# Graph network layers: GAT with GRU, GCN and top-p attention diffusion

A Trainium2 kernel in raw Bass, and a series of changes to it. Each change is traced through the code, then its result is given.

The 2708 nodes are padded to 22 tiles of 128 rows, and each layer is a block with one instruction stream per engine. `pipelined` issues the first steps singly, runs pairs of steps in a `Fori`, and finishes singly, while two buffers alternate by parity and counting semaphores (`reuse`, `moved`, `Chain`) order the engines. `diffusion_step` works on 11 pairs of tiles: ScalarE accumulates the moments `sl` and `sq`, Pool's `guess` turns them into a starting threshold, and ScalarE exponentiates the logits in `E`. VectorE then searches a top-p threshold per row in `search_round`, verifies it against `target`, and falls back to `exact_thresholds` and `split_ties` under a `dve.If`. In the same pipeline TensorE multiplies the masked probabilities of the previous pair.

## The inputs

The reference program's inputs, by name, type and shape:

~~~text
x: float32 [2708, 256]
adj: float32 [2708, 2708]
L0_gnn_W: float32 [256, 256]
L0_gnn_a: float32 [512, 1]
L0_gnn_w_ih: float32 [768, 256]
L0_gnn_w_hh: float32 [768, 256]
L0_gnn_b_ih: float32 [768]
L0_gnn_b_hh: float32 [768]
L1_gnn_W: float32 [256, 256]
L2_gnn_W1: float32 [64, 256]
L2_gnn_W2: float32 [64, 64]
L2_gnn_W3: float32 [64, 256]
L2_gnn_U1: float32 [2, 256, 256]
L2_gnn_U2: float32 [2, 256, 256]
L2_gnn_ln_g: float32 [256]
L2_gnn_ln_b: float32 [256]
L3_gnn_W1: float32 [256, 32]
L3_gnn_W2: float32 [32, 256, 256]
L3_gnn_b: float32 [32, 256]
~~~

## The kernel

This version passes the check below. Parts that the changes do not touch are left out, as marked.

~~~python
import concourse.bass as bass
from concourse import mybir
from contextlib import ExitStack
F32 = mybir.dt.float32
F16 = mybir.dt.float16
BF16 = mybir.dt.bfloat16
F8 = mybir.dt.float8e4
I32 = mybir.dt.int32
ALU = mybir.AluOpType
ACT = mybir.ActivationFunctionType
AX = mybir.AxisListType
N, D = 2708, 256
T = -(-N // 128)
NP = T * 128
DA = 64
K3 = 32
BANK = 512
CB = BANK // 128
CHUNKS = [(b, min(CB, T - b)) for b in range(0, T, CB)]
NCH = len(CHUNKS)
LCH = [(c, min(BANK, N - c)) for c in range(0, N, BANK)]
NL = len(LCH)
SH = 1024.0
SP = 8192.0
SX = 8.0
SW = 4096.0
EPS = 1e-5
TOP_P = 0.9
SLOPE = 0.2
LOWEST = 0x38000000
Z90 = 1.2815516
PLAIN, ROUNDS, MORE = 3, 6, 3
BITS = 27
W3C = K3 * D // BANK
def pipelined(eng, stages, count=T):
    deepest = max(lag for lag, _ in stages)
    first = deepest + deepest % 2 + 2
    pairs = (count - first) // 2
    def step(s):
        for lag, f in stages:
            if 0 <= s - lag < count:
                f(s - lag, (s - lag) % 2)
    for s in range(first):
        step(s)
    with eng.Fori(0, pairs, 1) as i:
        for u in range(2):
            for lag, f in stages:
                f(i * 2 + (first + u - lag), (first + u - lag) % 2)
    for s in range(first + 2 * pairs, count + deepest):
        step(s)
class Chain:
    def __init__(self, eng, sem, base=0):
        self.eng, self.sem, self.base, self.n = eng, sem, base, 0
# ... lines 54 to 57 left out
def reuse(eng, sem, t, per=1, buffers=2):
    if not (isinstance(t, int) and t < buffers):
        eng.wait_ge(sem, t * per + (1 - buffers) * per)
def moved(eng, sem, t, k):
    eng.wait_ge(sem[k], t * 8 + (16 - 8 * k))
# ... lines 63 to 65 left out
def cols(a, t, width=D, off=0, n=None):
    return a[:, bass.ds(t * width + off, n or width)]
# ... lines 68 to 71 left out
class Core:
    def __init__(self, nc, ctx):
        self.nc = nc
        sb = self.sb = lambda name, shape, dt=F32, c=ctx: c.enter_context(nc.sbuf_tensor(name, shape, dt))
# ... lines 76 to 84 left out
        self.bank = [ctx.enter_context(nc.psum_tensor(f"bank{b}", [128, BANK], F32)) for b in range(8)]
        self.fences = {e: ctx.enter_context(nc.semaphore(n)) for n, e in
                       (("act_fence", nc.scalar), ("pe_fence", nc.tensor), ("dve_fence", nc.vector),
                        ("pool_fence", nc.gpsimd))}
    def fence(self, eng):
        eng.sem_inc(self.fences[eng], 1)
def constants(core, x):
    nc = core.nc
    with nc.cleanup_on_exit(), ExitStack() as ctx:
        x_loaded = nc.alloc_semaphore("x_loaded")
        zeroed = nc.alloc_semaphore("zeroed")
        block = ctx.enter_context(nc.Block())
        @block.sync
        def _(sp):
            sp.dma_start(core.X[:].rearrange("p (t f) -> p t f", t=T),
                         x.rearrange("(t p) f -> p t f", p=128)).then_inc(x_loaded, 16)
            sp.wait_ge(x_loaded, 16)
        @block.gpsimd
        def _(pool):
            pool.memset(core.idf[:], 0.0).then_inc(zeroed, 1)
            pool.memset(core.idh[:], 0.0).then_inc(zeroed, 1)
            pool.memset(core.onesh[:], 1.0)
            pool.wait_ge(zeroed, 2)
            for m in (core.idf, core.idh):
                pool.affine_select(out=m[:], in_=m[:], compare_op=ALU.not_equal, fill=1.0, base=0,
                                   pattern=[[-1, 128]], channel_multiplier=1)
def rsqrt_vector(dve, root_ready, chain, v, r, root, a, b):
    dve.wait_ge(root_ready, 1)
    c = Chain(dve, chain)
    c(dve.reciprocal(a[:], root[:]))
    c(dve.tensor_tensor(b[:], a[:], a[:], ALU.mult))
# ... lines 116 to 118 left out
def layernorm(core, name, src, relu=True, parts=False, scale_rows=None, affine=None, x_kept=None):
    nc, X, H, HL = core.nc, core.X, core.H, core.HL
    with nc.cleanup_on_exit(), ExitStack() as ctx:
        sem = {k: nc.alloc_semaphore(f"{name}_{k}")
# ... lines 123 to 129 left out
        if affine:
            gb = [sb(n, [128, D]) for n in ("g", "b")]
        block = ctx.enter_context(nc.Block())
        if affine:
            @block.sync
            def _(sp):
                for a, dram in zip(gb, affine):
                    sp.dma_start(a[:], dram.partition_broadcast(128)).then_inc(sem["affine_loaded"], 16)
                sp.dma_start(X[:].rearrange("p (t f) -> p t f", t=T),
                             x_kept.rearrange("(t p) f -> p t f", p=128)).then_inc(sem["affine_loaded"], 16)
        @block.vector
        def _(dve):
            def statistics(t, k):
                dve.bn_stats(stats[:, k, :], cols(src, t)).then_inc(sem["stats_done"], 1)
                dve.wait_ge(sem["stats_done"], t + 1)
                core.fence(dve)
                dve.bn_aggr(mv2[:, k, :], stats[:, k, :]).then_inc(sem["aggregated"], 1)
                dve.wait_ge(sem["aggregated"], t * 2 + 1)
# ... lines 148 to 167 left out
            def scale_and_add(t, k):
                dve.wait_ge(sem["rows_done"], t + 1)
                c = Chain(dve, sem["affine_steps"], t * 2)
                c(dve.tensor_tensor(cols(H, t), cols(H, t), gb[0][:], ALU.mult))
                c(dve.tensor_tensor(cols(H, t), cols(H, t), gb[1][:], ALU.add))
                dve.tensor_tensor(cols(X, t), cols(X, t), cols(H, t), ALU.add)
            if affine:
# ... lines 175 to 179 left out
        def _(act):
            act.wait_ge(sem["var_ready"], 1)
            act.activation(root[:], ve[:], ACT.Sqrt).then_inc(sem["root_ready"], 1)
            act.wait_ge(sem["scales_ready"], 1)
            def rows(t, k):
                act.activation(cols(H, t), cols(src, t), ACT.Relu if relu else ACT.Identity,
                               bias=cols(nmr, t, 1), scale=cols(rstd, t, 1)).then_inc(sem["rows_done"], 1)
            def high(t, k):
                act.wait_ge(sem["scaled"], t + 1)
                core.fence(act)
                act.activation(hi(HL, t), u[k][:], ACT.Copy).then_inc(sem["hi_done"], 1)
            pipelined(act, [(0, rows), (1, high)] if parts else [(0, rows)])
# ... lines 192 to 206 left out
def attention_features(core, HLw, S, dB, dpB, dmin, W, a):
    nc, HL, idh = core.nc, core.HL, core.idh
    xt_bank, wh_bank = core.bank[0:2], core.bank[2:4]
    with nc.cleanup_on_exit(), ExitStack() as ctx:
        sem = lambda n: nc.alloc_semaphore(f"wh_{n}")
# ... lines 212 to 221 left out
        def _(sp):
            load_weight(sp, loaded, Wsb, W)
            sp.dma_start(aB[:], a.partition_broadcast(128)).then_inc(loaded, 16)
            sp.wait_ge(loaded, 32)
# ... lines 226 to 245 left out
        def _(act):
            def evacuate(t, k):
                reuse(act, wh_ready, t)
                act.wait_ge(xt_ready, t + 1)
                act.activation(xT[k][:], xt_bank[k][:, 0:D], ACT.Copy, scale=1 / SH).then_inc(xT_ready, 1)
            def high(t, k):
                act.wait_ge(wh_ready, t + 1)
                core.fence(act)
                act.activation(hi(HLw, t), wh_bank[k][:, 0:D], ACT.Copy, scale=SH).then_inc(hi_done, 1)
            pipelined(act, [(0, evacuate), (1, high)])
            for n, (b, m) in enumerate(CHUNKS):
                act.wait_ge(stored, n + 1)
                act.activation(dB[:, b * 128:(b + m) * 128], xt_bank[n % 2][:, 0:m * 128],
                               ACT.Copy).then_inc(dB_done, 1)
        @block.vector
        def _(dve):
# ... lines 262 to 279 left out
            dve.wait_ge(dB_done, NCH)
            c = Chain(dve, tail)
            c(dve.tensor_reduce(out=dmin[:], in_=dB[:, 0:N], op=ALU.min, axis=AX.X))
            c(dve.tensor_scalar(dmin[:], dmin[:], -1.0, None, ALU.add))
# ... lines 284 to 323 left out
def gat_gru(core, HLw, S, dpB, dmin, adj, adjT8, w_ih, w_hh, b_ih, b_hh):
    nc, X, H = core.nc, core.X, core.H
    p_bank, (a_bank, pv_bank, xt_bank, rz_bank, n_bank) = core.bank[0:3], core.bank[3:8]
    with nc.cleanup_on_exit(), ExitStack() as ctx:
        sem = lambda n: nc.alloc_semaphore(f"gat_{n}")
# ... lines 329 to 341 left out
        A = [sb(f"A{k}", [128, NP]) for k in range(2)]
        P = [sb(f"P{k}", [128, NP]) for k in range(2)]
# ... lines 344 to 358 left out
        def _(sp):
            load_weight(sp, loaded, wih, w_ih)
            load_weight(sp, loaded, whh, w_hh)
            sp.dma_start(bi[:], b_ih.partition_broadcast(128)).then_inc(loaded, 16)
            sp.dma_start(bh[:], b_hh.partition_broadcast(128)).then_inc(loaded, 16)
            def load(t, k):
                reuse(sp, p_ready, t)
                reuse(sp, aT_ready, t, NCH)
                sp.dma_start(A[k][:], adj[bass.ds(t * 128, 128), :]).then_inc(adj_loaded[k], 16)
            def store(t, k):
                sp.wait_ge(a8_done, t * NCH + NCH)
                sp.dma_start(adjT8[bass.ds(t * 128, 128), :], a8[k][:].bitcast(F16)).then_inc(a8_stored[k], 16)
            pipelined(sp, [(0, load), (2, store)])
            for t in (T - 2, T - 1):
                moved(sp, a8_stored, t, t % 2)
        @block.gpsimd
        def _(pool):
            for k in range(2):
                pool.memset(P[k][:, N:NP], 0.0).then_inc(padded, 1)
        @block.vector
        def _(dve):
# ... lines 380 to 398 left out
            def probabilities(t, k):
                dve.wait_ge(exp_done, t * 2 + 2)
                dve.tensor_tensor(P[k][:, 0:N], P[k][:, 0:N], E2[:], ALU.max).then_inc(merged, 1)
                dve.wait_ge(merged, t + 1)
                dve.scalar_tensor_tensor(out=P[k][:, 0:N], in0=P[k][:, 0:N], scalar=1.0, in1=A[k][:, 0:N],
# ... lines 404 to 428 left out
            def update(t, k):
                dve.wait_ge(n_done, t + 1)
                c = Chain(dve, gru_steps, t * 3)
                c(dve.tensor_tensor(hn[k][:], cols(H, t), inn[k][:], ALU.subtract))
                c(dve.scalar_tensor_tensor(out=hn[k][:], in0=rz[k][:, D:], scalar=1.0, in1=hn[k][:],
# ... lines 434 to 440 left out
        def _(act):
# ... lines 442 to 446 left out
            def transposed(t, k):
                def adjacency(n, b, m):
                    act.wait_ge(aT_ready, t * NCH + n + 1)
                    core.fence(act)
                    act.activation(a8[k][:, b * 128:(b + m) * 128], a_bank[:, 0:m * 128], ACT.Copy,
                                   saturate=False).then_inc(a8_done, 1)
# ... lines 453 to 467 left out
        def _(pe):
# ... lines 469 to 480 left out
            def product(t, k):
                reuse(pe, hp_ready, t, 3, buffers=1)
                pe.wait_ge(lo_done, t * NCH + NCH)
                pe.wait_ge(a8_done, t * NCH + NCH)
                core.fence(pe)
                probabilities_times(pe, pv_bank[:, 0:D], PhT[k], PlT[k], HLw)
                for j in range(T):
# ... lines 488 to 506 left out
def degrees(core):
    nc, deg = core.nc, core.deg
    with nc.cleanup_on_exit(), ExitStack() as ctx:
        root_ready, newton, step = (nc.alloc_semaphore(f"deg_{n}") for n in ("root", "newton", "step"))
# ... lines 511 to 513 left out
        def _(act):
            act.activation(root[:], deg[:], ACT.Sqrt).then_inc(root_ready, 1)
        @block.vector
        def _(dve):
            c = Chain(dve, step)
            c(dve.tensor_scalar(a[:], deg[:], 1.0, None, ALU.add))
            c(dve.reciprocal(core.rdeg1[:], a[:]))
            rsqrt_vector(dve, root_ready, newton, deg, core.dinv, root, a, b)
def gcn(core, adjT8, W):
    nc, X, HL = core.nc, core.X, core.HL
    y_bank, t_bank, o_bank = core.bank[0:2], core.bank[2:4], core.bank[4:6]
    with nc.cleanup_on_exit(), ExitStack() as ctx:
        sem = lambda n: nc.alloc_semaphore(f"gcn_{n}")
# ... lines 527 to 535 left out
        def _(sp):
            load_weight(sp, loaded, Wsb, W)
            def load(t, k):
                reuse(sp, y_ready, t)
                sp.dma_start(a8[k][:].bitcast(F16), adjT8[bass.ds(t * 128, 128), :]).then_inc(a8_loaded[k], 16)
            pipelined(sp, [(0, load)])
        @block.tensor
        def _(pe):
            pe.wait_ge(loaded, 16)
            def product(t, k):
                reuse(pe, y_done, t)
                moved(pe, a8_loaded, t, k)
                core.fence(pe)
                adjacency_times(pe, y_bank[k][:, 0:D], a8[k], HL).then_inc(y_ready, 1)
            def transposes(t, k):
                reuse(pe, yT_ready, t)
                pe.wait_ge(y_done, t + 1)
                for c in range(2):
                    last = pe.transpose(t_bank[k][:, c * 128:c * 128 + 128],
                                        y[k][:, c * 128:c * 128 + 128], core.idf[:])
                last.then_inc(yt_ready, 1)
            def weight(t, k):
                reuse(pe, added, t)
                pe.wait_ge(yT_ready, t + 1)
                times_weight(pe, o_bank[k][:, 0:D], yT[k], Wsb).then_inc(o_ready, 1)
            pipelined(pe, [(0, product), (1, transposes), (2, weight)])
        @block.scalar
        def _(act):
            def evacuate(t, k):
                reuse(act, o_ready, t)
                act.wait_ge(yt_ready, t + 1)
                act.activation(yT[k][:], t_bank[k][:, 0:D], ACT.Copy, scale=1 / SH).then_inc(yT_ready, 1)
            pipelined(act, [(1, evacuate)])
        @block.vector
        def _(dve):
            def scale(t, k):
                reuse(dve, yt_ready, t)
                dve.wait_ge(y_ready, t + 1)
                dve.tensor_scalar(y[k][:], y_bank[k][:, 0:D], cols(core.dinv, t, 1), None,
                                  ALU.mult).then_inc(y_done, 1)
            def add(t, k):
                dve.wait_ge(o_ready, t + 1)
                dve.tensor_tensor(cols(X, t), cols(X, t), o_bank[k][:, 0:D], ALU.add).then_inc(added, 1)
            pipelined(dve, [(0, scale), (2, add)])
def keys(core, name, src, kT, W3, x_kept=None):
    nc = core.nc
    t_bank, k_bank = core.bank[0:2], core.bank[2:4]
    with nc.cleanup_on_exit(), ExitStack() as ctx:
        sem = lambda n: nc.alloc_semaphore(f"{name}_{n}")
# ... lines 585 to 590 left out
        def _(sp):
            load_weight(sp, loaded, Wsb, W3)
            if x_kept is not None:
                sp.dma_start(x_kept.rearrange("(t p) f -> p t f", p=128),
                             core.X[:].rearrange("p (t f) -> p t f", t=T)).then_inc(saved, 16)
                sp.wait_ge(saved, 16)
        @block.tensor
        def _(pe):
            pe.wait_ge(loaded, 16)
            def transposes(t, k):
                reuse(pe, xT_ready, t)
                transpose_parts(pe, t_bank[k], src, t, core.idh).then_inc(xt_ready, 1)
            def product(t, k):
                reuse(pe, k_done, t)
                pe.wait_ge(xT_ready, t + 1)
                for c in range(2):
                    last = pe.matmul(k_bank[k][0:DA, 0:128], Wsb[:, c * DA:c * DA + DA],
                                     xT[k][:, c * 128:c * 128 + 128], start=c == 0, stop=c == 1)
                last.then_inc(k_ready, 1)
            pipelined(pe, [(0, transposes), (1, product)])
        @block.scalar
        def _(act):
            def evacuate(t, k):
                reuse(act, k_ready, t)
                act.wait_ge(xt_ready, t + 1)
                act.activation(xT[k][:], t_bank[k][:, 0:D], ACT.Copy, scale=1 / SH).then_inc(xT_ready, 1)
            pipelined(act, [(0, evacuate)])
        @block.vector
        def _(dve):
            def keep(t, k):
                dve.wait_ge(k_ready, t + 1)
                dve.tensor_scalar(kT[:, bass.ds(t * 128, 128)], k_bank[k][0:DA, 0:128], 1.0, None,
                                  ALU.mult).then_inc(k_done, 1)
            pipelined(dve, [(0, keep)])
def diffusion_step(core, name, srcA, srcF, dstA, dstF, kT, adjT8, W1, W2, U1, U2):
# ... lines 626 to 628 left out
    with nc.cleanup_on_exit(), ExitStack() as ctx:
        sem = lambda n: nc.alloc_semaphore(f"{name}_{n}")
        sb = lambda n, s, d=F32: core.sb(f"{name}_{n}", s, d, ctx)
        loaded, padded, a8_loaded = sem("loaded"), sem("padded"), [sem(f"a8_loaded{k}") for k in range(2)]
        q_ready, q_done, l_ready, l_done, top8_done, neg_max, moments, exp_done, guessed, guess_steps = (
            sem(n) for n in ("q_ready", "q_done", "l_ready", "l_done", "top8_done", "neg_max", "moments",
                             "exp_done", "guessed", "guess_steps"))
        search, verify, extra, exact, flag, p_ready = (
            sem(n) for n in ("search", "verify", "extra", "exact", "flag", "p_ready"))
# ... lines 638 to 644 left out
        E = [[sb(f"E{q}{j}", [128, N + 4]) for j in range(2)] for q in range(2)]
        M = [core.X[:, j * NP:(j + 1) * NP] for j in range(2)]
# ... lines 647 to 652 left out
        top8 = sb("top8", [128, 4 * 8])
        ga, gb, gc, gd = (sb(n, [128, 2]) for n in ("ga", "gb", "gc", "gd"))
        state = [sb(f"state{i}", [128, 4]) for i in range(2)]
        diff, excess1 = sb("diff", [128, 4]), sb("excess1", [128, 4])
        slope, high, answer, need, rq, kept, above, target, recip, recips = (
            sb(n, [128, 2]) for n in ("slope", "high", "answer", "need", "rq", "kept", "above", "target",
                                      "recip", "recips"))
        pos, moved4 = sb("pos", [128, 2], I32), sb("moved4", [128, 4], I32)
# ... lines 661 to 668 left out
        def _(sp):
            load_weight(sp, loaded, w1, W1)
            load_weight(sp, loaded, w2, W2, DA)
            load_weight(sp, loaded, u1, U1)
            load_weight(sp, loaded, u2, U2)
            def load(p, q):
                for j in range(2):
                    t = p * 2 + j
                    reuse(sp, pv_ready, t)
                    sp.dma_start(a8[j][:].bitcast(F16),
                                 adjT8[bass.ds(t * 128, 128), :]).then_inc(a8_loaded[j], 16)
            pipelined(sp, [(1, load)], T // 2)
        @block.gpsimd
        def _(pool):
            for j in range(2):
                pool.memset(M[j][:, N:NP], 0.0).then_inc(padded, 1)
            pool.memset(half[:], 0.5).then_inc(padded, 1)
            pool.wait_ge(padded, 3)
            def guess(p, q):
                reuse(pool, exp_done, p, 4)
                pool.wait_ge(moments, p * 4 + 4)
                pool.wait_ge(neg_max, p * 2 + 2)
                core.fence(pool)
                pool.sem_clear(guess_steps)
                c = Chain(pool, guess_steps)
                c(pool.tensor_scalar(ga[:], of(sl, q), 1 / N, None, ALU.mult))
                c(pool.tensor_tensor(gb[:], ga[:], ga[:], ALU.mult))
                c(pool.tensor_scalar(gc[:], of(sq, q), 1 / N, None, ALU.mult))
                c(pool.tensor_tensor(gb[:], gc[:], gb[:], ALU.subtract))
                c(pool.tensor_scalar(gb[:], gb[:], 0.0, None, ALU.max))
                c(pool.tensor_tensor(gc[:], gb[:], half[:, 0:2], ALU.pow))
                c(pool.tensor_tensor(ga[:], ga[:], of(nm, q), ALU.add))
                c(pool.tensor_tensor(ga[:], ga[:], gb[:], ALU.add))
                c(pool.tensor_scalar(gb[:], gc[:], -Z90, None, ALU.add))
                c(pool.tensor_scalar(gd[:], gc[:], -Z90, None, ALU.mult))
                c(pool.tensor_tensor(ga[:], ga[:], gd[:], ALU.add))
                pool.tensor_scalar(of(t0, q), ga[:], 0.0, None, ALU.min).then_inc(guessed, 1)
                c(pool.tensor_tensor(gd[:], gb[:], gb[:], ALU.mult))
                pool.tensor_scalar(of(r0, q), gd[:], 40.0, None, ALU.min).then_inc(guessed, 1)
                pool.tensor_scalar(of(sl, q), gc[:], 2.5066 / N, None, ALU.mult).then_inc(guessed, 1)
                pool.wait_ge(guessed, p * 3 + 3)
                core.fence(pool)
            pipelined(pool, [(0, guess)], T // 2)
        @block.tensor
        def _(pe):
            pe.wait_ge(loaded, 64)
            pe.wait_ge(padded, 3)
            def multiply(p, q):
                for j in range(2):
                    t = p * 2 + j
                    pe.wait_ge(p_ready, t + 1)
                    transpose_rows(pe, p_bank, M[j], core.idf, lo_done, pT_ready, t)
                    reuse(pe, u_added, t, buffers=1)
                    pe.wait_ge(lo_done, t * NCH + NCH)
                    moved(pe, a8_loaded, t, j)
                    core.fence(pe)
                    probabilities_times(pe, pv_bank[:, 0:D], PhT, PlT, srcA)
                    for part, ap in enumerate((hi, lo)):
# ... lines 727 to 737 left out
            def logits(p, q):
                for j in range(2):
# ... lines 740 to 747 left out
                    pe.wait_ge(q_done, t * 3 + 2)
                    core.fence(pe)
                    pe.matmul(q_bank[0:DA, 3 * 128:], w2[:], q1[:], start=True, stop=True).then_inc(q_ready, 1)
                    pe.wait_ge(q_done, t * 3 + 3)
# ... lines 752 to 758 left out
        def _(act):
            def multiply(p, q):
                for j in range(2):
# ... lines 762 to 765 left out
                    if dstA is not None:
                        core.fence(act)
                        act.activation(hi(dstA, t), va[:], ACT.Copy).then_inc(v_hi, 1)
                        act.activation(hi(dstF, t), vf[:], ACT.Copy).then_inc(v_hi, 1)
# ... lines 770 to 786 left out
                        act.wait_ge(moments, t * 2)
                    act.activation(junk2[:], E[q][j][:, 0:N], ACT.Identity,
                                   accum_out=at(sl, q, j)).then_inc(moments, 1)
                    act.wait_ge(moments, t * 2 + 1)
                    act.activation(junk2[:], E[q][j][:, 0:N], ACT.Square,
                                   accum_out=at(sq, q, j)).then_inc(moments, 1)
            def exponentials(p, q):
                act.wait_ge(top8_done, p * 2 + 2)
                act.activation(of(nm, q), top8[:, 16 * q:16 * q + 16:8], ACT.Copy, scale=-1.0).then_inc(neg_max, 2)
                act.wait_ge(neg_max, p * 2 + 2)
                for j in range(2):
                    e8 = top8[:, 16 * q + 8 * j:16 * q + 8 * j + 8]
                    act.activation(E[q][j][:, 0:N], E[q][j][:, 0:N], ACT.Exp, bias=at(nm, q, j),
                                   accum_out=at(Z, q, j))
                    act.activation(e8, e8, ACT.Exp, bias=at(nm, q, j)).then_inc(exp_done, 1)
                act.wait_ge(guessed, p * 3 + 3)
                act.activation(of(t0, q), of(t0, q), ACT.Exp).then_inc(exp_done, 1)
                act.activation(of(r0, q), of(r0, q), ACT.Exp, scale=0.5).then_inc(exp_done, 1)
            pipelined(act, [(2, multiply), (0, logits), (0, exponentials)], T // 2)
        @block.vector
        def _(dve):
            def lows(t, j):
                low_parts(dve, p_bank, PhT, PlT, hi_done, lo_done, t)
            def take(t, j):
                reuse(dve, vt_ready, t, buffers=1)
                if dstA is not None:
                    reuse(dve, v_lo, t, 2, buffers=1)
                dve.wait_ge(pv_ready, t + 1)
                dve.tensor_scalar(va[:], pv_bank[:, 0:D], at(rk, 0, j), 1 / SP, ALU.mult,
                                  ALU.mult).then_inc(taken, 1)
                dve.tensor_scalar(vf[:], f_bank[:, 0:D], cols(core.rdeg1, t, 1), None,
# ... lines 818 to 826 left out
            def below(c, q, j, t, out, excess):
                c(dve.scalar_tensor_tensor(out=out, in0=E[q][j][:, 0:N + 1], scalar=t, in1=E[q][j][:, 0:N + 1],
                                           op0=ALU.is_lt, op1=ALU.mult, accum_out=excess))
            def crossing(c, values, excess):
                for j in range(2):
                    v = values[:, 8 * j:8 * j + 8]
                    c(dve.tensor_tensor_scan(out=run8[:, 8 * j:8 * j + 8], data0=v, data1=v, initial=0.0,
                                             op0=ALU.add, op1=ALU.bypass))
                ex8 = excess.unsqueeze(2).to_broadcast([128, 2, 8])
                three = lambda a: a[:].rearrange("p (j e) -> p j e", j=2)
                c(dve.tensor_tensor(three(sel8), three(run8), ex8, ALU.is_ge))
                c(dve.tensor_tensor(sel8[:], sel8[:], values, ALU.mult))
                c(dve.tensor_reduce(out=rq[:], in_=three(sel8), op=ALU.max, axis=AX.X))
            def search_round(c, q, n, top):
                S, Snext, Slast = state[n % 2], state[1 - n % 2], state[1 - n % 2]
                t, y = S[:, 0:2], S[:, 2:4]
                for j in range(2):
                    below(c, q, j, S[:, j:j + 1], M[j][:, 0:N + 1] if top else junk[:], S[:, 2 + j:3 + j])
                if n:
                    c(dve.tensor_tensor(diff[:], S[:], Slast[:], ALU.subtract))
                    c(dve.scalar_tensor_tensor(out=diff[:], in0=diff[:], scalar=-1.0, in1=diff[:],
                                               op0=ALU.mult, op1=ALU.max))
                    c(dve.tensor_scalar(diff[:], diff[:], 1e-30, None, ALU.max))
                    c(dve.reciprocal(recip[:], diff[:, 2:4]))
                    c(dve.tensor_tensor(recip[:], recip[:], diff[:, 0:2], ALU.mult))
                    c(dve.scalar_tensor_tensor(out=recip[:], in0=slope[:], scalar=0.25, in1=recip[:],
                                               op0=ALU.mult, op1=ALU.max))
                    c(dve.scalar_tensor_tensor(out=slope[:], in0=slope[:], scalar=4.0, in1=recip[:],
                                               op0=ALU.mult, op1=ALU.min))
                c(dve.tensor_scalar(pos[:], y, 0.0, None, ALU.is_gt))
                if top:
                    for j in range(2):
                        c(dve.max(next8[:, 8 * j:8 * j + 8], M[j][:, 0:N]))
                    crossing(c, next8[:], y)
                    c(dve.tensor_tensor(rq[:], rq[:], pos[:], ALU.mult))
                    c(dve.tensor_tensor(answer[:], answer[:], rq[:], ALU.max))
                    c(dve.tensor_copy(excess1[:, 0:2], next8[:, 7:16:8]))
                    c(dve.tensor_tensor(excess1[:, 2:4], y, run8[:, 7:16:8], ALU.subtract))
# ... lines 865 to 868 left out
                c(dve.copy_predicated(high[:], pos[:], t))
                c(dve.scalar_tensor_tensor(out=need[:], in0=t, scalar=3.5, in1=y, op0=ALU.mult, op1=ALU.subtract))
                c(dve.tensor_tensor(need[:], need[:], slope[:], ALU.mult))
                c(dve.tensor_tensor(need[:], need[:], t, ALU.add))
                c(dve.scalar_tensor_tensor(out=need[:], in0=t, scalar=0.4, in1=need[:], op0=ALU.mult, op1=ALU.max))
                c(dve.scalar_tensor_tensor(out=need[:], in0=t, scalar=2.5, in1=need[:], op0=ALU.mult, op1=ALU.min))
                c(dve.tensor_tensor(Snext[:, 0:2], need[:], high[:], ALU.min))
            def any_row(c, two):
                c(dve.tensor_tensor(flags[:, 0:1], two[:, 0:1], two[:, 1:2], ALU.max))
                c(dve.transpose(flagsT[:], flags[:]))
                c(dve.tensor_reduce(out=flag_any[:], in_=flagsT[:], op=ALU.max, axis=AX.X))
                got = [dve.value_load(flag_any[32 * g:32 * g + 1, 0:1], min_val=0, max_val=1) for g in range(4)]
                return got[0] + got[1] + got[2] + got[3]
            def at_or_above(c, q, j, t, sums, op=ALU.is_ge):
                c(dve.scalar_tensor_tensor(out=M[j][:, 0:N + 1], in0=E[q][j][:, 0:N + 1], scalar=t,
                                           in1=E[q][j][:, 0:N + 1], op0=op, op1=ALU.mult,
                                           accum_out=sums[:, j:j + 1]))
            def exact_thresholds(q):
                for j in range(2):
                    dve.sem_clear(extra)
                    c = Chain(dve, extra)
                    c(dve.memset(bits, LOWEST))
                    c(dve.memset(bit, 1 << BITS - 1))
                    with dve.Fori(0, BITS, 1):
                        dve.sem_clear(exact)
                        c = Chain(dve, exact)
                        c(dve.tensor_tensor(trial, bits, bit, ALU.bitwise_or))
                        c(dve.tensor_single_scalar(bit, bit, 1, op=ALU.logical_shift_right))
                        at_or_above(c, q, j, trial.bitcast(F32), kept)
                        c(dve.tensor_tensor(verdict, kept[:, j:j + 1], target[:, j:j + 1], ALU.is_ge))
                        c(dve.copy_predicated(bits, verdict, trial))
                    dve.sem_clear(exact)
                    c = Chain(dve, exact)
                    c(dve.tensor_copy(answer[:, j:j + 1], bits.bitcast(F32)))
                    at_or_above(c, q, j, answer[:, j:j + 1], above, ALU.is_gt)
            def split_ties(c, q):
                for j in range(2):
                    e, m, a = E[q][j][:, 0:N], M[j][:, 0:N], answer[:, j:j + 1]
                    c(dve.tensor_scalar(m, e, a, None, ALU.is_equal))
                    c(dve.tensor_tensor_scan(out=m, data0=m, data1=m, initial=0.0, op0=ALU.add, op1=ALU.bypass))
                    c(dve.tensor_scalar(m, m, -1.0, a, ALU.add, ALU.mult))
                    c(dve.tensor_scalar(m, m, above[:, j:j + 1], target[:, j:j + 1], ALU.add, ALU.is_lt))
                    c(dve.scalar_tensor_tensor(out=m, in0=e, scalar=a, in1=m, op0=ALU.is_gt, op1=ALU.max))
                    c(dve.scalar_tensor_tensor(out=m, in0=e, scalar=a, in1=m, op0=ALU.is_ge, op1=ALU.mult))
                    c(dve.scalar_tensor_tensor(out=m, in0=e, scalar=1.0, in1=m, op0=ALU.mult, op1=ALU.mult,
                                               accum_out=kept[:, j:j + 1]))
            def top_p(p, q, others):
                others(0)
                dve.wait_ge(exp_done, p * 4 + 4)
                core.fence(dve)
                dve.sem_clear(search)
                c = Chain(dve, search)
                S, e8 = state[0], top8[:, 16 * q:16 * q + 16]
                c(dve.tensor_scalar(target[:], of(Z, q), TOP_P, None, ALU.mult))
                c(dve.tensor_scalar(need[:], of(Z, q), TOP_P - 1, None, ALU.mult))
                for j in range(2):
                    c(dve.tensor_copy(E[q][j][:, N:N + 1], need[:, j:j + 1]))
                c(dve.tensor_tensor(slope[:], of(sl, q), of(r0, q), ALU.mult))
                c(dve.tensor_tensor(excess1[:, 2:4], of(Z, q), need[:], ALU.add))
                crossing(c, e8, excess1[:, 2:4])
                c(dve.tensor_copy(answer[:], rq[:]))
                c(dve.tensor_copy(high[:], e8[:, 7:16:8]))
                c(dve.tensor_scalar(need[:], need[:], -0.99 / N, None, ALU.mult))
                c(dve.tensor_tensor(need[:], need[:], of(t0, q), ALU.max))
                c(dve.tensor_tensor(S[:, 0:2], need[:], high[:], ALU.min))
                for n in range(ROUNDS):
                    if n == PLAIN:
# ... lines 936 to 938 left out
                def more(n):
                    dve.sem_clear(flag)
                    c = Chain(dve, flag)
                    S = state[n % 2]
                    c(dve.tensor_scalar(need[:], answer[:], 0.0, None, ALU.is_le))
                    got = any_row(c, need)
                    with dve.If(got > 0):
                        dve.sem_clear(extra)
                        c = Chain(dve, extra)
                        search_round(c, q, n, True)
                        c(dve.tensor_tensor(need[:], state[n % 2][:, 0:2], high[:], ALU.is_ge))
                        c(dve.tensor_tensor(need[:], need[:], state[n % 2][:, 0:2], ALU.mult))
                        c(dve.tensor_scalar(rq[:], state[n % 2][:, 2:4], 0.0, None, ALU.is_le))
                        c(dve.tensor_tensor(need[:], need[:], rq[:], ALU.mult))
                        c(dve.tensor_tensor(answer[:], answer[:], need[:], ALU.max))
                        if n + 1 < ROUNDS + MORE:
                            more(n + 1)
                more(ROUNDS)
                dve.sem_clear(verify)
                c = Chain(dve, verify)
                for j in range(2):
                    at_or_above(c, q, j, answer[:, j:j + 1], kept)
                c(dve.tensor_tensor(need[:], kept[:], answer[:], ALU.subtract))
                c(dve.tensor_tensor(need[:], need[:], target[:], ALU.is_ge))
                c(dve.tensor_tensor(rq[:], kept[:], target[:], ALU.is_lt))
                c(dve.tensor_tensor(need[:], need[:], rq[:], ALU.max))
                got = any_row(c, need)
                with dve.If(got > 0):
                    dve.sem_clear(flag)
                    c = Chain(dve, flag)
                    for j in range(2):
                        at_or_above(c, q, j, answer[:, j:j + 1], above, ALU.is_gt)
                    c(dve.tensor_tensor(need[:], above[:], target[:], ALU.is_ge))
                    c(dve.tensor_tensor(need[:], need[:], rq[:], ALU.max))
                    unsolved = any_row(c, need)
                    with dve.If(unsolved > 0):
                        exact_thresholds(q)
                    dve.sem_clear(exact)
                    split_ties(Chain(dve, exact), q)
                dve.sem_clear(search)
                c = Chain(dve, search)
                c(dve.scalar_tensor_tensor(out=need[:], in0=of(Z, q), scalar=1e-12, in1=kept[:],
                                           op0=ALU.mult, op1=ALU.max))
                dve.reciprocal(rk[:, 0:2], need[:]).then_inc(p_ready, 2)
            rk = recips
            dve.memset(flags[:], 0.0).then_inc(flag, 1)
            dve.wait_ge(flag, 1)
            def step(p, q, search=True, last=True, first=True):
                def others(n):
                    before, after = (p - 1) * 2, (p + 1) * 2
                    if last and n == 0:
                        lows(before, 0)
                    if last and n == 2:
                        take(before, 0)
                    if last and n == 3:
                        update(before, 0)
                        lows(before + 1, 1)
                    if last and n == 4:
                        take(before + 1, 1)
                    if last and n == 5:
                        update(before + 1, 1)
                    if first and n == 5:
                        largest(p + 1, 1 - q)
                    if n is None and last:
                        dve.wait_ge(pT_ready, (before + 1) * NCH + NCH)
                if search:
                    top_p(p, q, others)
                else:
                    for n in (0, 1, 2, 3, 4, 5):
                        others(n)
            def largest(p, q):
                for j in range(2):
                    t = p * 2 + j
                    dve.wait_ge(l_done, t * NL + NL)
                    core.fence(dve)
                    dve.max(top8[:, 16 * q + 8 * j:16 * q + 8 * j + 8], E[q][j][:, 0:N]).then_inc(top8_done, 1)
            G = T // 2
            largest(0, 0)
            step(0, 0, last=False)
            step(1, 1)
            with dve.Fori(0, (G - 3) // 2, 1) as i:
                for u in range(2):
                    step(i * 2 + 2 + u, u)
            for p in range(2 + (G - 3) // 2 * 2, G):
                step(p, p % 2, first=p + 1 < G)
            step(G, G % 2, search=False, first=False)
def filters(core, X3, W1, W2, b):
    nc, H, HL = core.nc, core.H, core.HL
    xt_bank, n_bank, w_bank = core.bank[0:2], core.bank[2:4], core.bank[4:8]
    KF = K3 * D
    with nc.cleanup_on_exit(), ExitStack() as ctx:
        sem = lambda n: nc.alloc_semaphore(f"fil_{n}")
# ... lines 1031 to 1038 left out
        PIECE = 2 * D
# ... lines 1040 to 1047 left out
        PIECES = 2 * KF // PIECE
        block = ctx.enter_context(nc.Block())
        @block.sync
        def _(sp):
            load_weight(sp, loaded, w1, W1)
            sp.dma_start(bsb[:], b).then_inc(loaded, 16)
            for n in range(PIECES):
                c, col = n * PIECE // KF, n * PIECE % KF
                if n >= 2:
                    sp.wait_ge(w_scaled, n - 1)
                    sp.wait_ge(w_lo, n - 1)
                sp.dma_start(raw[n % 2][:], W2[c * 128:c * 128 + 128, col:col + PIECE]).then_inc(raw_loaded[n % 2], 16)
        @block.vector
        def _(dve):
# ... lines 1062 to 1071 left out
            def weigh(t, k):
                dve.wait_ge(node_done, t * 2 + 2)
                reuse(dve, x_lo, t)
                c = Chain(dve, weighted, t * K3)
                for n in range(K3):
                    ps = w_bank[n // 2 % 4][:, n % 2 * D:n % 2 * D + D]
# ... lines 1078 to 1093 left out
        def _(act):
# ... lines 1095 to 1107 left out
            def high(t, k):
                act.wait_ge(scaled, t + 1)
                core.fence(act)
                act.activation(hi(X3, t), acc[k][:], ACT.Copy).then_inc(x_hi, 1)
            pipelined(act, [(0, features), (1, nodes), (2, high)])
# ... lines 1113 to 1143 left out
def gather(core, X3, adjT8, out):
    nc, X, H = core.nc, core.X, core.H
    with nc.cleanup_on_exit(), ExitStack() as ctx:
        sem = lambda n: nc.alloc_semaphore(f"out_{n}")
# ... lines 1148 to 1153 left out
        def _(sp):
            def load(t, k):
                reuse(sp, ready, t)
                sp.dma_start(a8[k][:].bitcast(F16), adjT8[bass.ds(t * 128, 128), :]).then_inc(a8_loaded[k], 16)
            def store(t, k):
                sp.wait_ge(finished, t + 1)
                sp.dma_start(out[bass.ds(t * 128, 128), :], y[k][:]).then_inc(stored[k], 16)
            pipelined(sp, [(0, load), (2, store)])
            for t in (T - 2, T - 1):
                moved(sp, stored, t, t % 2)
        @block.tensor
        def _(pe):
            def product(t, k):
                reuse(pe, summed, t)
                moved(pe, a8_loaded, t, k)
                core.fence(pe)
                adjacency_times(pe, core.bank[k][:, 0:D], a8[k], X3).then_inc(ready, 1)
            pipelined(pe, [(0, product)])
        @block.vector
        def _(dve):
            def add(t, k):
                reuse_moved(dve, stored, t, k)
                dve.wait_ge(ready, t + 1)
                dve.scalar_tensor_tensor(out=y[k][:], in0=core.bank[k][:, 0:D], scalar=1 / SX,
                                         in1=cols(H, t), op0=ALU.mult, op1=ALU.add).then_inc(summed, 1)
                dve.wait_ge(summed, t + 1)
                dve.scalar_tensor_tensor(out=y[k][:], in0=y[k][:], scalar=0.0, in1=cols(X, t),
                                         op0=ALU.max, op1=ALU.add).then_inc(finished, 1)
            pipelined(dve, [(0, add)])
def build(nc, x, adj, L0_W, L0_a, L0_w_ih, L0_w_hh, L0_b_ih, L0_b_hh, L1_W, L2_W1, L2_W2, L2_W3, L2_U1, L2_U2,
          L2_g, L2_b, L3_W1, L3_W2, L3_b, out):
    with ExitStack() as whole:
        core = Core(nc, whole)
        adjT8 = nc.dram_tensor("adjT8", [NP, NP // 2], F16, kind="Internal").ap()
        x_kept = nc.dram_tensor("x_kept", [NP, D], F32, kind="Internal").ap()
# ... lines 1189 to 1215 left out
def kernel(**inputs):
# ... lines 1217 to 1245 left out
    for name, a in arrays.items():
        fed[f"in_{name}"] = rows(a)
        args.append(nc.dram_tensor(f"in_{name}", a.shape, mybir.dt.from_np(a.dtype), kind="ExternalInput").ap())
    args.append(nc.dram_tensor("out_0", (NP, D), F32, kind="ExternalOutput").ap())
# ... lines 1250 to 1252 left out
~~~

## The check

Each version is built for the chip and then run in the instruction-level simulator with its race detector on. The run must end, and the outputs must be finite and agree with the reference within bounds. A version can fail by a data race (a PSUM bank conflict among them), a semaphore race, a deadlock, NaN or inf, wrong values, a read of memory that it has not written, or a refusal by the build. The simulator fills memory that was never written with NaN and refuses most reads of bytes that still belong to an earlier tile.

## Change 1, to the kernel above

~~~diff
--- before.py
+++ after.py
@@ -689,8 +689,7 @@
                 pool.wait_ge(moments, p * 4 + 4)
                 pool.wait_ge(neg_max, p * 2 + 2)
                 core.fence(pool)
-                pool.sem_clear(guess_steps)
-                c = Chain(pool, guess_steps)
+                c = Chain(pool, guess_steps, p * 11)
                 c(pool.tensor_scalar(ga[:], of(sl, q), 1 / N, None, ALU.mult))
                 c(pool.tensor_tensor(gb[:], ga[:], ga[:], ALU.mult))
                 c(pool.tensor_scalar(gc[:], of(sq, q), 1 / N, None, ALU.mult))
@@ -703,11 +702,11 @@
                 c(pool.tensor_scalar(gd[:], gc[:], -Z90, None, ALU.mult))
                 c(pool.tensor_tensor(ga[:], ga[:], gd[:], ALU.add))
                 pool.tensor_scalar(of(t0, q), ga[:], 0.0, None, ALU.min).then_inc(guessed, 1)
-                c(pool.tensor_tensor(gd[:], gb[:], gb[:], ALU.mult))
+                pool.tensor_tensor(gd[:], gb[:], gb[:], ALU.mult).then_inc(guessed, 1)
+                pool.wait_ge(guessed, p * 4 + 2)
                 pool.tensor_scalar(of(r0, q), gd[:], 40.0, None, ALU.min).then_inc(guessed, 1)
                 pool.tensor_scalar(of(sl, q), gc[:], 2.5066 / N, None, ALU.mult).then_inc(guessed, 1)
-                pool.wait_ge(guessed, p * 3 + 3)
-                core.fence(pool)
+                pool.wait_ge(guessed, p * 4 + 4)
             pipelined(pool, [(0, guess)], T // 2)
         @block.tensor
         def _(pe):
@@ -799,7 +798,7 @@
                     act.activation(E[q][j][:, 0:N], E[q][j][:, 0:N], ACT.Exp, bias=at(nm, q, j),
                                    accum_out=at(Z, q, j))
                     act.activation(e8, e8, ACT.Exp, bias=at(nm, q, j)).then_inc(exp_done, 1)
-                act.wait_ge(guessed, p * 3 + 3)
+                act.wait_ge(guessed, p * 4 + 4)
                 act.activation(of(t0, q), of(t0, q), ACT.Exp).then_inc(exp_done, 1)
                 act.activation(of(r0, q), of(r0, q), ACT.Exp, scale=0.5).then_inc(exp_done, 1)
             pipelined(act, [(2, multiply), (0, logits), (0, exponentials)], T // 2)
~~~

The change stops clearing `guess_steps`, starts its `Chain` at `p * 11`, moves the `gd` product onto `guessed`, renumbers the waits on `guessed` to four per pair, and drops the closing fence in `guess`. Two things are to be checked: whether each `guess` adds exactly eleven to `guess_steps`, and whether the increments of `guessed` match the waits at `p * 4 + 2` and `p * 4 + 4`.

After the diff `guess` makes eleven `c(...)` calls, writing `ga`, `gb`, `gc`, `gb`, `gb`, `gc`, `ga`, `ga`, `gb`, `gd`, `ga`. `pipelined(pool, [(0, guess)], T // 2)` runs it once for each `p` from 0 to 10. `guess_steps` therefore stands at `p * 11` when pair `p` begins, which is the base given to `Chain`, so an older step cannot satisfy a new wait.

`guessed` is raised by the writes of `of(t0, q)`, `gd`, `of(r0, q)` and `of(sl, q)`, four per pair. The closing wait of the previous pair leaves it at `p * 4`. Only the first two of the four are issued before `pool.wait_ge(guessed, p * 4 + 2)`, so `gd` is finished when `of(r0, q)` reads it.

The dropped fence was a `sem_inc`; the wait at `p * 4 + 4` still holds the next pair back on the same Pool queue. `exponentials` waits for the same value and only then issues its last two of four `exp_done` increments, so `top_p` reads `of(sl, q)` after Pool has written it.

Verdict: it passes the check.

Result: the version passed the check.

## Change 2, to the kernel above

~~~diff
--- before.py
+++ after.py
@@ -28,6 +28,7 @@
 TOP_P = 0.9
 SLOPE = 0.2
 LOWEST = 0x38000000
+ROUNDING = 2e-6
 Z90 = 1.2815516
 PLAIN, ROUNDS, MORE = 3, 6, 3
 BITS = 27
@@ -959,8 +960,10 @@
                 for j in range(2):
                     at_or_above(c, q, j, answer[:, j:j + 1], kept)
                 c(dve.tensor_tensor(need[:], kept[:], answer[:], ALU.subtract))
-                c(dve.tensor_tensor(need[:], need[:], target[:], ALU.is_ge))
-                c(dve.tensor_tensor(rq[:], kept[:], target[:], ALU.is_lt))
+                c(dve.scalar_tensor_tensor(out=need[:], in0=need[:], scalar=1 - ROUNDING, in1=target[:],
+                                           op0=ALU.mult, op1=ALU.is_ge))
+                c(dve.scalar_tensor_tensor(out=rq[:], in0=kept[:], scalar=1 + ROUNDING, in1=target[:],
+                                           op0=ALU.mult, op1=ALU.is_lt))
                 c(dve.tensor_tensor(need[:], need[:], rq[:], ALU.max))
                 got = any_row(c, need)
                 with dve.If(got > 0):
~~~

The change adds the constant `ROUNDING` and scales by it the two sums that the verification in `top_p` compares with `target`. Two things are to be checked: whether every row that the scaled tests accept has an `answer` whose kept set agrees with the reference within bounds, and whether `rq` and the unscaled test on `above` treat each row rightly once the `dve.If` branch is entered.

`target` is 0.9 of `Z`, and `kept` sums the entries at or above `answer`. When `kept` reaches `target` and `kept - answer` does not, the set is minimal. The scaled tests admit two more cases, each one boundary entry away, and only where that sum lies within 2e-6 of `target`. `Z` and `kept` are separate fp32 accumulations over 2708 entries; each addition may round by 6e-8, so about 33 roundings span the band and summing order decides that entry anyway. Other wrong answers are caught: a boundary entry exceeds 0.1 `Z` / 2708, about 4.1e-5 of `target`, twenty times the margin.

Inside the branch, a row with `kept` just under `target` is not in `rq`. Unless the pair goes to `exact_thresholds`, in `split_ties` each of its ties passes the `ALU.is_lt` test, so all stay and `kept` is the same set's sum. A row with `above` at or over `target` sets `need` in the unscaled test and sends the pair to `exact_thresholds`. A row with `above` below `target` keeps ties until the sum reaches it. `rq` still enters the second `any_row` for rows that keep too little.

Verdict: it passes the check.

Result: the version passed the check.

## Change 3, on top of change 1

~~~diff
--- before.py
+++ after.py
@@ -688,7 +688,6 @@
                 reuse(pool, exp_done, p, 4)
                 pool.wait_ge(moments, p * 4 + 4)
                 pool.wait_ge(neg_max, p * 2 + 2)
-                core.fence(pool)
                 c = Chain(pool, guess_steps, p * 11)
                 c(pool.tensor_scalar(ga[:], of(sl, q), 1 / N, None, ALU.mult))
                 c(pool.tensor_tensor(gb[:], ga[:], ga[:], ALU.mult))
@@ -843,9 +842,6 @@
                     below(c, q, j, S[:, j:j + 1], M[j][:, 0:N + 1] if top else junk[:], S[:, 2 + j:3 + j])
                 if n:
                     c(dve.tensor_tensor(diff[:], S[:], Slast[:], ALU.subtract))
-                    c(dve.scalar_tensor_tensor(out=diff[:], in0=diff[:], scalar=-1.0, in1=diff[:],
-                                               op0=ALU.mult, op1=ALU.max))
-                    c(dve.tensor_scalar(diff[:], diff[:], 1e-30, None, ALU.max))
                     c(dve.reciprocal(recip[:], diff[:, 2:4]))
                     c(dve.tensor_tensor(recip[:], recip[:], diff[:, 0:2], ALU.mult))
                     c(dve.scalar_tensor_tensor(out=recip[:], in0=slope[:], scalar=0.25, in1=recip[:],
@@ -914,7 +910,6 @@
             def top_p(p, q, others):
                 others(0)
                 dve.wait_ge(exp_done, p * 4 + 4)
-                core.fence(dve)
                 dve.sem_clear(search)
                 c = Chain(dve, search)
                 S, e8 = state[0], top8[:, 16 * q:16 * q + 16]
@@ -1009,7 +1004,6 @@
                 for j in range(2):
                     t = p * 2 + j
                     dve.wait_ge(l_done, t * NL + NL)
-                    core.fence(dve)
                     dve.max(top8[:, 16 * q + 8 * j:16 * q + 8 * j + 8], E[q][j][:, 0:N]).then_inc(top8_done, 1)
             G = T // 2
             largest(0, 0)
~~~

The change removes the fences after the waits in `guess`, `top_p` and `largest`, and removes the absolute value and the `1e-30` floor applied to `diff` in `search_round`. Two things are to be checked: whether the waits alone order the instructions that follow them, `dve.sem_clear(search)` included, and whether `slope` stays finite and rightly signed for every `diff` that two successive states can give.

Each removed fence is `eng.sem_inc(self.fences[eng], 1)`. The waits on `neg_max`, `exp_done` and `l_done` stay on the same queues in front of the instructions that read `nm`, `Z` and `E`, and `dve.sem_clear(search)` still stands behind `dve.wait_ge(exp_done, p * 4 + 4)`. The data read after them are complete, so the second place decides.

`below` sums the entries under each threshold into `S[:, 2:4]`. Exponentials are not negative, so this excess never falls as the threshold rises; where both states hold sums made by `below`, both halves of `diff` share a sign and the quotient keeps the right one without the absolute value.

Zero is the trouble. `search_round` handles every row of the pair, solved or not. Two successive thresholds with no entry between them select the same entries and give the same sum bit for bit; so do two thresholds that `ALU.min` cuts to the same `high`. `diff[:, 2:4]` is then 0, where the floor formerly made it 1e-30. `c(dve.reciprocal(recip[:], diff[:, 2:4]))` puts infinity into `recip`, and where `diff[:, 0:2]` is also 0 the next product is NaN.

Verdict: it produces NaN or inf.

Result: the version produced NaN or inf.

~~~text
NonfiniteError: step0_recip has 12 nonfinite elements, 4.6875%
~~~

## Change 4, on top of change 1

~~~diff
--- before.py
+++ after.py
@@ -689,7 +689,8 @@
                 pool.wait_ge(moments, p * 4 + 4)
                 pool.wait_ge(neg_max, p * 2 + 2)
                 core.fence(pool)
-                c = Chain(pool, guess_steps, p * 11)
+                pool.sem_clear(guess_steps)
+                c = Chain(pool, guess_steps)
                 c(pool.tensor_scalar(ga[:], of(sl, q), 1 / N, None, ALU.mult))
                 c(pool.tensor_tensor(gb[:], ga[:], ga[:], ALU.mult))
                 c(pool.tensor_scalar(gc[:], of(sq, q), 1 / N, None, ALU.mult))
~~~

The change puts back `pool.sem_clear(guess_steps)` at the start of each `guess` and starts its `Chain` from zero where it started from `p * 11`. Two things are to be checked: whether every increment of and wait on `guess_steps` from the previous pair is complete and ordered before the clear, and whether the waits of the new `Chain` count only increments made after it.

In the version it starts from, each pair ends with `pool.wait_ge(guessed, p * 4 + 4)`. The four `guessed` increments come from instructions issued after the eleven `c(...)` steps on the same Pool queue. The Trainium skill, in its GPSIMD Engine Reference, says that a Q7 core begins an instruction after finishing its share of the one before, and that completion needs all eight cores. When `guessed` reaches `p * 4 + 4`, all eleven steps have therefore completed and `guess_steps` holds 11. The chain binds `pool` to `guess_steps`, so its waits lie on that queue too, ahead of the next pair. `pool.sem_clear(guess_steps)` comes after the closing wait, the next pair's own waits and `core.fence(pool)`.

The new `Chain(pool, guess_steps)` has base 0, and its first step is issued behind the clear in Pool's stream. With no older increment outstanding, the count rises from 0 through 11 by this pair's steps alone, and each step's number matches its own increment. Pair 0 clears a count that is already 0. The waits on `guessed` keep four increments per pair, so `exponentials` is still ordered after `of(sl, q)`.

Verdict: it passes the check.

Result: the version passed the check.
